# A change to a kernel

A Trainium2 kernel in raw Bass. Each change is traced through the code before it is run; then its result is given, and at the end why.

## The inputs

The reference program's inputs, by name, type and shape:

~~~text
x: float32 [2, 1024, 288]
cond_1152: float32 [2, 288]
L0_cond_P: float32 [288, 64]
L0_cond_W: float32 [2016, 288]
L0_cond_b: float32 [2016]
L1_cond_w_mod: float32 [288, 1728]
L1_cond_b_mod: float32 [1728]
L1_cond_w_qkv: float32 [288, 864]
L1_cond_b_qkv: float32 [864]
L1_cond_g_q: float32 [18]
L1_cond_g_k: float32 [18]
L1_cond_w_proj: float32 [288, 288]
L1_cond_b_proj: float32 [288]
L1_cond_w1: float32 [288, 1152]
L1_cond_b1: float32 [1152]
L1_cond_w2: float32 [1152, 288]
L1_cond_b2: float32 [288]
~~~

## The kernel

This version passes the check below. Parts that the changes do not touch are left out, as marked.

~~~python
from contextlib import ExitStack
import numpy as np
import concourse.bass as bass
from concourse import mybir
F32 = mybir.dt.float32
F16 = mybir.dt.float16
ALU = mybir.AluOpType
ACT = mybir.ActivationFunctionType
AX = mybir.AxisListType
B, T, H = 2, 1024, 288
D = 64
NH, HD = 16, 18
MLP = 4 * H
P128 = 128
TILES = T // P128
NT = B * TILES
KC = 96
NC = H // KC
HG = 4
GROUPS = B * NH // HG
GW = HG * HD
PARTS = 3
ROWS = 64
HP = HG // 2
PV_LAG = 2
EPS = 1e-6
LAG = 8
SQUARINGS = 8
TAYLOR = 6
ROUNDS = SQUARINGS + TAYLOR
FF = MLP // P128
CH = 256
CHUNKS = B * T // CH
SH_MSA, SC_MSA, G_MSA, SH_MLP, SC_MLP, G_MLP = range(6)
T_AFTER = {9: 0, 12: 1}
O_AFTER = 3
# ... lines 37 to 49 left out
RING_PAIRS, RING_LEN = ring_units()
RING_AT = {p: (kind, n) for pair in RING_PAIRS for kind, n, p in pair}
def build(nc, x, cond_t, P, P_t, W_fold, b_fold, w_mod, b_mod_cols, b_mod, w_qkv, b_qkv, g_q, g_k,
          w_proj, b_proj, w1, b1_cols, w2, b2, out):
    with ExitStack() as ctx:
        def sb(name, shape, dt=F32):
            return ctx.enter_context(nc.sbuf_tensor(name, shape, dt))
        def sem(name):
            return ctx.enter_context(nc.semaphore(name))
        ps = ctx.enter_context(nc.psum_tensor("ps", [P128, 8, 512], F32))
        ident = sb("ident", [P128, P128])
        ident16 = sb("ident16", [P128, P128], F16)
        neg_half = sb("neg_half", [P128, 32])
        x_sb = sb("x_sb", [P128, NT, H])
        o_tok = sb("o_tok", [P128, GROUPS, TILES, GW])
        w_proj_sb = sb("w_proj_sb", [KC, NC, H])
# ... lines 66 to 71 left out
        var_eps = sb("var_eps", [P128, 2])
        rstd = sb("rstd", [P128, 2])
        xn = sb("xn", [P128, H])
        x_cur = sb("x_cur", [P128, 2, H])
        eps_layer = sb("eps_layer", [P128, 1])
        eps_head = sb("eps_head", [P128, 32])
        bias_row = sb("bias_row", [P128, 3 * H])
        g_row = sb("g_row", [P128, H])
        qkn = sb("qkn", [P128, GROUPS, TILES, 2, HG, HD])
        v_all = sb("v_all", [P128, GROUPS, TILES, HG, HD])
        arena1 = sb("arena1", [P128, 8192])
        w_qkv_sb = arena1[0:KC, 0:NC * 3 * H].rearrange("p (c n) -> p c n", c=NC)
        z0_all = arena1[0:D, 2592:2592 + NT * P128].rearrange("p (t k) -> p t k", t=NT)
        xT = arena1[0:KC, 4640:4640 + 2 * NC * P128].rearrange("p (j c k) -> p j c k", j=2, c=NC)
        qk_c = arena1[:, 5408:5408 + 2 * H].rearrange("p (a f) -> p a f", a=2)
        qk_sq = arena1[:, 5984:5984 + 2 * H].rearrange("p (a f) -> p a f", a=2)
        k_g = arena1[:, 6560:6560 + H]
        head_ssq = arena1[:, 6848:6848 + 32]
        head_var = arena1[:, 6880:6880 + 32]
        head_rstd = arena1[:, 6912:6912 + 32]
        z_slot = arena1[0:D, 6944:6944 + 2 * P128].rearrange("p (j k) -> p j k", j=2)
        Y = arena1[0:D, 7200:7200 + B * H].rearrange("p (b f) -> p b f", b=B)
        prob = arena1[:, :].rearrange("p (s q) -> p s q", s=8)
        arena2 = sb("arena2", [P128, 11328])
        Wf = arena2[0:KC, 0:NC * 2048].rearrange("p (c n) -> p c n", c=NC)
        w_mod_sb = arena2[0:KC, 6144:6144 + NC * 6 * H].rearrange("p (c n) -> p c n", c=NC)
        qk_op = arena2[:, 0:4096].bitcast(F16).rearrange("p (s a h t) -> p s a h t", s=2, a=2, h=HP)
        qk_split = arena2[:, 4096:6144].bitcast(F16).rearrange("p (t a h r) -> p t a h r", t=TILES, a=2, h=HG)
        hid = arena2[:, 0:FF * CH].rearrange("p (m t) -> p m t", m=FF)
        xn2T = arena2[0:KC, 2304:2304 + NC * CH].rearrange("p (c t) -> p c t", c=NC)
# ... lines 102 to 129 left out
        bf = sb("bf", [32, D])
# ... lines 131 to 153 left out
        X = qk_mem[0:D, 256:768].rearrange("p (s m j) -> p s m j", s=2, m=4)
        FW = qk_mem[0:D, 768:896].rearrange("p (b j) -> p b j", b=B)
# ... lines 156 to 165 left out
        v_dram = nc.dram_tensor("v_scratch", [B, 4, 512], F32).ap()
# ... lines 167 to 180 left out
        hx_psum, hx_ready, z0_psum, z0_ready = sem("hx_psum"), sem("hx_ready"), sem("z0_psum"), sem("z0_ready")
        mod_psum, modrow_ready, modT_psum, modcol_ready = sem("mod_psum"), sem("modrow_ready"), sem("modT_psum"), sem("modcol_ready")
        gate_psum, gate_ready, wsum_ready, wscale, wcen_ready, rows_ready = (
            sem("gate_psum"), sem("gate_ready"), sem("wsum_ready"), sem("wscale"), sem("wcen_ready"), sem("rows_ready"))
        zslot_ready = [sem(f"zslot_ready{j}") for j in range(2)]
        xkept = [sem(f"xkept{j}") for j in range(2)]
        rot_ready, xrot_ready, stats_ready, mv_ready = sem("rot_ready"), sem("xrot_ready"), sem("stats_ready"), sem("mv_ready")
        vareps_ready, rstd_ready, xn_ready, xT_psum, xT_ready = sem("vareps_ready"), sem("rstd_ready"), sem("xn_ready"), sem("xT_psum"), sem("xT_ready")
        qkv_psum = [sem(f"qkv_psum{j}") for j in range(2)]
        qkv_used = [sem(f"qkv_used{j}") for j in range(2)]
        qkc_ready, sq_ready, ssq_ready, kg_ready, hvar_ready, hrstd_ready, qkn_ready = (
            sem("qkc_ready"), sem("sq_ready"), sem("ssq_ready"), sem("kg_ready"), sem("hvar_ready"), sem("hrstd_ready"), sem("qkn_ready"))
        split_h, split_ready = sem("split_h"), sem("split_ready")
        t_psum, op_ready, s_ready, exp_done, pv_done = sem("t_psum"), sem("op_ready"), sem("s_ready"), sem("exp_done"), sem("pv_done")
        vop_set, vop_ready, oacc_ready, oT_psum, den_ready, o_ready = (
# ... lines 196 to 207 left out
        block = ctx.enter_context(nc.Block())
        def wait(eng, s, value):
            if not isinstance(value, int) or value > 0:
                eng.wait_ge(s, value)
        def pairs_of(eng, body):
            half = TILES // 2
            for b in range(B):
                with eng.Fori(0, half - 1) as i:
                    body(half * b + i, TILES * b + 2 * i, b, b)
                body(half * (b + 1) - 1, TILES * (b + 1) - 2, b, b + 1 if b + 1 < B else None)
        @block.sync
        def _(sp):
            sp.dma_start(P_sb[:, :, :], P.rearrange("(c p) d -> p c d", p=KC)).then_inc(p_loaded, 16)
            sp.dma_start(P_top[:, :], P[0:D, :]).then_inc(p_loaded, 16)
            sp.dma_start(cond_sb[:, :, :], cond_t.rearrange("(c p) b -> p c b", p=KC)).then_inc(cond_loaded, 16)
            for b in range(B):
                sp.dma_start(x_sb[:, TILES * b:TILES * b + TILES, :],
                             x[b].rearrange("(t p) f -> p t f", p=P128)).then_inc(x_loaded, 16)
            sp.dma_start(Wf, W_fold.rearrange("(c p) n -> p c n", p=KC)).then_inc(wf_loaded, 16)
            sp.dma_start(bf[:, :], b_fold).then_inc(wf_loaded, 16)
            sp.dma_start(Pt_sb[:, :], P_t).then_inc(wf_loaded, 16)
            sp.dma_start(w_qkv_sb, w_qkv.rearrange("(c p) n -> p c n", p=KC)).then_inc(wqkv_loaded, 16)
            sp.dma_start(bias_row[:, :], b_qkv.partition_broadcast(P128)).then_inc(wqkv_loaded, 16)
            sp.dma_start(w_mod_sb, w_mod.rearrange("(c p) n -> p c n", p=KC)).then_inc(mod_loaded, 16)
            sp.dma_start(bm_col, b_mod_cols).then_inc(mod_loaded, 16)
            for row, g in ((gq_row, g_q), (gk_row, g_k)):
                sp.dma_start(row.rearrange("p (h d) -> p h d", d=HD),
                             g.partition_broadcast(NH).partition_broadcast(P128)).then_inc(row_loaded, 16)
            for r, blk in enumerate((G_MSA, G_MLP)):
                sp.dma_start(bm_row[:, r, :], b_mod[H * blk:H * blk + H].partition_broadcast(P128)).then_inc(row_loaded, 16)
            for r, bias in enumerate((b_proj, b2)):
                sp.dma_start(bo_row[:, r, :], bias.partition_broadcast(P128)).then_inc(row_loaded, 16)
            sp.dma_start(w_proj_sb[:, :, :], w_proj.rearrange("(c p) n -> p c n", p=KC)).then_inc(proj_loaded, 16)
            sp.dma_start(b1_sb[:, :], b1_cols).then_inc(proj_loaded, 16)
            sp.wait_ge(vsb_ready, 1)
            for b in range(B):
                sp.dma_start(v_dram[b], v_sb[b:b + 97:32, :]).then_inc(v_stored, 16)
            sp.wait_ge(v_stored, 16 * B)
            sp.dma_start(fold, v_dram.rearrange("b g (r j) -> (g r) b j", j=D)).then_inc(fold_loaded, 16)
            sp.wait_ge(split_ready, 4 * (GROUPS // 2))
            sp.dma_start(w1_sb, w1.rearrange("(c p) n -> p c n", p=KC)).then_inc(w1_loaded, 16)
            sp.wait_ge(split_ready, 4 * GROUPS)
            sp.dma_start(w2_sb, w2.rearrange("(m p) n -> p m n", p=P128)).then_inc(w2_loaded, 16)
            out_t = out.rearrange("b (c j p) f -> (b c) p j f", p=P128, j=2)
            with sp.Fori(0, CHUNKS) as c:
                for j in range(2):
                    sp.wait_ge(y_ready[j], c + 1)
                    sp.dma_start(out_t[bass.ds(c, 1), :, j, :].rearrange("c p f -> p (c f)"), y_out[:, j, :]).then_inc(y_stored[j], 16)
            for j in range(2):
                sp.wait_ge(y_stored[j], 16 * CHUNKS)
        @block.gpsimd
        def _(pool):
            n_const = 0
            def step(ins):
                nonlocal n_const
                n_const += 1
                ins.then_inc(const_step, 1)
                pool.wait_ge(const_step, n_const)
            def select(ap, op, fill, base, pattern, mult):
                return pool.affine_select(out=ap, in_=ap, compare_op=op, fill=fill, base=base, pattern=pattern,
                                          channel_multiplier=mult)
# ... lines 269 to 301 left out
            def diagonal_rsqrt():
                nonlocal n_rs
                n_rs += 1
                pool.wait_ge(diag_ready, n_rs)
                pool.tensor_tensor(diag_rs[:, :], diag[:, :], neg_half[0:D, 0:1], ALU.pow).then_inc(diagrs_ready, 1)
# ... lines 307 to 322 left out
            for part, mask in ((v_up, fold_up), (v_low, fold_low)):
                pool.tensor_tensor(part, fold_b, mask[:, :].unsqueeze(1).broadcast_to([32, B, D]), ALU.mult).then_inc(vparts_ready, 1)
            pool.wait_ge(row_loaded, 16 * 6)
            pool.tensor_tensor(g_row[:, :], gq_row, gk_row, ALU.mult).then_inc(rows_ready, 1)
            pool.wait_ge(rows_ready, 1)
            pool.tensor_scalar(g_row[:, :], g_row[:, :], float(HD), None, ALU.mult).then_inc(rows_ready, 1)
            for _ in range(4):
                diagonal_rsqrt()
            pool.wait_ge(gate_ready, 4)
            for r in range(2):
                for b in range(B):
                    pool.tensor_tensor(gate_bias[:, r, b, :], gate[:, r, b, :], bo_row[:, r, :], ALU.mult).then_inc(rows_ready, 1)
            def layer_rstd(n, j):
                pool.wait_ge(mv_ready, n + 1)
                pool.tensor_tensor(var_eps[:, 0:1], mean_var[:, 0, 1:2], eps_layer[:, :], ALU.add).then_inc(vareps_ready, 1)
                pool.wait_ge(vareps_ready, n + 1)
                pool.tensor_tensor(rstd[:, 0:1], var_eps[:, 0:1], neg_half[:, 0:1], ALU.pow).then_inc(rstd_ready, 1)
                pool.tensor_copy(x_sb[:, bass.ds(n, 1), :].rearrange("p t f -> p (t f)"), x_cur[:, j, :]).then_inc(xkept[j], 1)
            def heads(n):
                pool.wait_ge(qkc_ready, 2 * n + 2)
                wait(pool, qkn_ready, 2 * n)
                pool.tensor_tensor(k_g, qk_c[:, 1, :], g_row[:, :], ALU.mult).then_inc(kg_ready, 1)
                pool.wait_ge(ssq_ready, n + 1)
                pool.tensor_tensor(head_var, head_ssq, eps_head[:, :], ALU.add).then_inc(hvar_ready, 1)
                pool.wait_ge(hvar_ready, n + 1)
                pool.tensor_tensor(head_rstd, head_var, neg_half[:, :], ALU.pow).then_inc(hrstd_ready, 1)
            layer_rstd(0, 0)
            def pair_a(pair, n0, b, b_next):
                layer_rstd(n0 + 1, 1)
                heads(n0)
                if b_next is not None:
                    layer_rstd(n0 + 2, 0)
                heads(n0 + 1)
            pairs_of(pool, pair_a)
            pool.memset(v_op[:, :, :, :, HD:HD + 1], 1.0).then_inc(vop_set, 1)
            pool.memset(v_op[:, :, :, :, HD + 1:32], 0.0).then_inc(vop_set, 1)
            pool.memset(qk_split[:, :, :, :, PARTS * HD:ROWS], 0.0).then_inc(vop_set, 1)
            def copy_v(g, par):
                wait(pool, pv_done, 16 * g)
                pool.tensor_copy(v_op[:, par, :, :, 0:HD].rearrange("p t h d -> p (t h) d"),
                                 v_all[:, bass.ds(g, 1), :, :, :].rearrange("p g t h d -> p (g t h) d")).then_inc(vop_ready, 1)
            pool.wait_ge(qkn_ready, 2 * NT)
            pool.wait_ge(qkv_used[1], NT // 2)
            copy_v(0, 0)
            copy_v(1, 1)
            with pool.Fori(0, GROUPS // 2 - 1) as i:
# ... lines 369 to 372 left out
            def c_inputs(n, j, b):
                t = n - TILES * b
                wait(pool, oT2_psum, n - 1)
                pool.tensor_copy(o_row[:, j, :].rearrange("p (g f) -> p g f", g=4),
                                 o_tok[:, 4 * b:4 * b + 4, bass.ds(t, 1), :].rearrange("p g t f -> p g (t f)")).then_inc(orow_ready, 1)
                wait(pool, x2_ready, n - 1)
                pool.tensor_tensor(x_gb[:, j, :], x_sb[:, bass.ds(n, 1), :].rearrange("p t f -> p (t f)"),
                                   gate_bias[:, 0, b, :], ALU.add).then_inc(xgb_ready, 1)
            def c_rstd(n, j):
                pool.wait_ge(mv2_ready, n + 1)
                pool.tensor_tensor(var_eps[:, j:j + 1], mean_var[:, j, 1:2], eps_layer[:, :], ALU.add).then_inc(vareps2_ready, 1)
                pool.wait_ge(vareps2_ready, n + 1)
                pool.tensor_tensor(rstd[:, j:j + 1], var_eps[:, j:j + 1], neg_half[:, 0:1], ALU.pow).then_inc(rstd2_ready, 1)
            def c_out_residual(c_no, n, j, b):
                wait(pool, y_ready[j], c_no)
                pool.tensor_tensor(x_gb2[:, j, :], x_cur[:, j, :],
                                   gate_bias[:, 1, b, :], ALU.add).then_inc(xgb2_ready[j], 1)
            def c_front(n0, b):
                for j in range(2):
                    c_inputs(n0 + j, j, b)
                for j in range(2):
                    c_rstd(n0 + j, j)
            pool.wait_ge(o_ready, GROUPS)
            c_front(0, 0)
            def chunk_c(c_no, n0, b, b_next):
                for j in range(2):
                    c_out_residual(c_no, n0 + j, j, b)
                if b_next is not None:
                    c_front(n0 + 2, b_next)
            pairs_of(pool, chunk_c)
        @block.scalar
        def _(act):
            act.wait_ge(cond_loaded, 16)
            act.activation(ex[:, :, :], cond_sb[:, :, :], ACT.Exp, scale=-1.0).then_inc(silu_step, 1)
            def head_tile(n):
                act.wait_ge(hx_psum, n + 1)
                act.activation(xT_head[:, n % 2, :, :], ps[0:KC, 5, 0:NC * P128].rearrange("p (c k) -> p c k", c=NC),
                               ACT.Copy).then_inc(hx_ready, 1)
                act.wait_ge(z0_psum, n + 1)
                act.activation(z0_all[:, n, :], ps[0:D, 6, 0:P128], ACT.Copy).then_inc(z0_ready, 1)
# ... lines 413 to 425 left out
            def expm_round(n):
                j = TAYLOR - n
                act.wait_ge(xp_ready, n + 1)
                act.activation(X[:, n % 2, :, :], ps[0:D, 3 + (n + 1) % 2, 0:4 * D].rearrange("p (m j) -> p m j", m=4),
                               ACT.Copy, scale=1.0 / j if j > 1 else 1.0).then_inc(x_ready, 1)
            for n in range(4):
                expm_round(n)
            act.wait_ge(mod_psum, 1)
            act.activation(mod_row[:, 0, :], ps[:, 5, 0:H], ACT.Copy).then_inc(modrow_ready, 1)
            act.activation(mod_row[0:64, 1, :], ps[0:64, 6, 0:H], ACT.Copy).then_inc(modrow_ready, 1)
            for n in range(4, ROUNDS):
                expm_round(n)
            act.wait_ge(k_psum, 1)
            act.activation(FW, ps[0:D, 3, 0:B * D].rearrange("p (b j) -> p b j", b=B), ACT.Copy).then_inc(k_ready, 1)
            act.wait_ge(k_psum, 2)
            act.activation(Kt, ps[0:D, 4, 0:B * D].rearrange("p (b j) -> p b j", b=B), ACT.Copy).then_inc(k_ready, 1)
            for b in range(B):
                act.wait_ge(k_psum, 3 + b)
                act.activation(Y[:, b, :], ps[0:D, 5 + b, 0:H], ACT.Copy).then_inc(k_ready, 1)
            def fill_z(n, j):
                wait(act, rot_ready, n - 1)
                act.activation(z_slot[:, j, :], z0_all[:, bass.ds(n, 1), :].rearrange("p t k -> p (t k)"),
                               ACT.Copy).then_inc(zslot_ready[j], 1)
            act.wait_ge(z0_ready, NT)
            fill_z(0, 0)
            fill_z(1, 1)
            def tile_a(pair, n, j, b, fill):
                act.wait_ge(xT_psum, n + 1)
                wait(act, qkv_psum[j], 3 * pair)
                for c in range(NC):
                    ins = act.activation(xT[:, j, c, :], ps[0:KC, 1, P128 * c:P128 * c + P128], ACT.Identity,
                                         scale=mod_col[:, SC_MSA, c, b:b + 1], bias=mod_col[:, SH_MSA, c, b:b + 1])
                ins.then_inc(xT_ready, 1)
                if fill:
                    fill_z(n + 2, j)
                act.wait_ge(qkc_ready, 2 * n + 2)
                wait(act, ssq_ready, n)
                act.activation(qk_sq, qk_c, ACT.Square).then_inc(sq_ready, 1)
            act.wait_ge(modcol_ready, 3)
            def pair_a(pair, n0, b, b_next):
                for j in range(2):
                    tile_a(pair, n0 + j, j, b, b_next is not None)
            pairs_of(act, pair_a)
            def exp_unit(g, u):
                act.wait_ge(s_ready, 32 * g + u + 1)
                wait(act, pv_done, 16 * g + u // 2 - 3)
                act.activation(prob[:, u % 8, :], ps[:, 2 * slot_of(u):2 * slot_of(u) + 2, :].rearrange("p a q -> p (a q)"),
                               ACT.Exp, scale=HD ** -0.5).then_inc(exp_done, 1)
            def slot_of(u):
                return next(p for pair in RING_PAIRS for kind, n, p in pair if (kind, n) == ("S", u)) % 3
            def group_b(g):
                for u in range(32):
                    exp_unit(g, u)
# ... lines 479 to 483 left out
            def c_turn_o(n, j):
                act.wait_ge(oT2_psum, n + 1)
                wait(act, proj_ready, n - 1)
                act.activation(oT2[:, j, :, :], ps[0:KC, 0, 0:NC * P128].rearrange("p (c k) -> p c k", c=NC),
                               ACT.Copy).then_inc(oT2_ready, 1)
            def c_turn_x(n, j, b):
                act.wait_ge(xT2_psum, n + 1)
                for c in range(NC):
                    ins = act.activation(xn2T[:, c, P128 * j:P128 * j + P128], ps[0:KC, 2, P128 * c:P128 * c + P128], ACT.Identity,
                                         scale=mod_col[:, SC_MLP, c, b:b + 1], bias=mod_col[:, SH_MLP, c, b:b + 1])
                ins.then_inc(xT2_ready, 1)
# ... lines 495 to 509 left out
        def _(pe):
            Z, M, N = ps[:, 0, :], ps[:, 1, :], ps[:, 2, :]
# ... lines 512 to 519 left out
            def update_z(k):
                pe.wait_ge(zrow_ready, k + 1)
                pe.wait_ge(zcol_ready, k + 1)
                pe.matmul(Z[0:D, k + 1:k + 1 + D], z_col[:, :], z_row[:, k + 1:k + 1 + D], start=False, stop=False,
                          skip_group_check=True).then_inc(z_ready, 1)
            def update_mn(k):
                pe.wait_ge(w_ready, k + 1)
                pe.wait_ge(c_ready, k + 1)
                pe.matmul(M[0:D, k + 1:D], m_col[:, k % 2, :], w_row[:, k % 2, k + 1:D], start=False, stop=False,
                          skip_group_check=True).then_inc(m_ready, 1)
                pe.matmul(N[0:D, k + 1:D], w_row[:, k % 2, :], m_col[:, k % 2, k + 1:D], start=False, stop=False,
                          skip_group_check=True).then_inc(n_ready, 1)
            def head_turn(n):
                if n == 0:
                    pe.wait_ge(x_loaded, 32)
                wait(pe, hx_ready, n)
                for c in range(NC):
                    mm = pe.transpose(ps[0:KC, 5, P128 * c:P128 * c + P128], x_sb[:, n, KC * c:KC * c + KC], ident[:, :])
                mm.then_inc(hx_psum, 1)
            def head_z0(n):
                pe.wait_ge(hx_ready, n + 1)
                wait(pe, z0_ready, n)
                for c in range(NC):
                    mm = pe.matmul(ps[0:D, 6, 0:P128], P_sb[:, c, :], xT_head[:, n % 2, c, :], start=(c == 0), stop=(c == NC - 1))
                mm.then_inc(z0_psum, 1)
# ... lines 545 to 552 left out
            def lower_half():
                pe.wait_ge(vparts_ready, 2)
                for b in range(B):
                    mm = pe.matmul(ps[0:D, 4, 32 * b:32 * b + 32], v_low[:, b, :], flip[0:32, 32:64], start=True, stop=True)
                mm.then_inc(lowT_psum, 1)
# ... lines 558 to 591 left out
            def modulation_columns():
                pe.wait_ge(modrow_ready, 2)
                for c in range(NC):
                    pe.transpose(ps[0:KC, 7, P128 * c:P128 * c + P128], mod_row[:, 0, KC * c:KC * c + KC], ident[:, :])
                    mm = pe.transpose(ps[0:KC, 6, P128 * c:P128 * c + 64], mod_row[0:64, 1, KC * c:KC * c + KC], ident[0:64, 0:64])
                mm.then_inc(modT_psum, 1)
            def gate_rows(r, b):
                wait(pe, gate_ready, 2 * r + b)
                if r == 0:
                    mm = pe.matmul(ps[:, 5, 0:H], ident[:, 64 + b:65 + b].broadcast_to([P128, P128]), mod_row[:, 0, :], start=True, stop=True)
                else:
                    mm = pe.matmul(ps[:, 5, 0:H], ident[0:64, 32 + b:33 + b].broadcast_to([64, P128]), mod_row[0:64, 1, :], start=True, stop=True)
                mm.then_inc(gate_psum, 1)
# ... lines 605 to 627 left out
            E = X[:, (ROUNDS - 1) % 2, :, :]
# ... lines 629 to 637 left out
            for b in range(B):
                pe.matmul(ps[0:D, 5 + b, 0:H], Kt[:, b, :], Pt_sb[:, :], start=True, stop=True).then_inc(k_psum, 1)
            pe.wait_ge(k_ready, 4)
            def rotate(n, j, b, uses):
                pe.wait_ge(zslot_ready[j], uses + 1)
                wait(pe, xrot_ready, n)
                pe.matmul(ps[:, 0, 0:H], z_slot[:, j, :], Y[:, b, :], start=True, stop=True).then_inc(rot_ready, 1)
            def turn(n):
                pe.wait_ge(xn_ready, n + 1)
                wait(pe, xT_ready, n)
                for c in range(NC):
                    mm = pe.transpose(ps[0:KC, 1, P128 * c:P128 * c + P128], xn[:, KC * c:KC * c + KC], ident[:, :])
                mm.then_inc(xT_psum, 1)
            def qkv(n, j, uses):
                pe.wait_ge(xT_ready, n + 1)
                wait(pe, qkv_used[j], uses)
                for a in range(3):
                    for c in range(NC):
                        mm = pe.matmul(ps[:, 2 + 3 * j + a, 0:H], xT[:, j, c, :], w_qkv_sb[:, c, H * a:H * a + H],
                                       start=(c == 0), stop=(c == NC - 1))
                    mm.then_inc(qkv_psum[j], 1)
            pe.wait_ge(wcen_ready, NC)
            pe.wait_ge(modcol_ready, 3)
            rotate(0, 0, 0, 0)
            def pair_a(pair, n0, b, b_next):
                turn(n0)
                rotate(n0 + 1, 1, b, pair)
                qkv(n0, 0, pair)
                turn(n0 + 1)
                if b_next is not None:
                    rotate(n0 + 2, 0, b_next, pair + 1)
                qkv(n0 + 1, 1, pair)
            pairs_of(pe, pair_a)
            def bank(slot, a):
                return ps[:, 2 * slot + a, :]
            def slot_free(g, p, before, after):
                back = (p - 3) % RING_LEN
                while back not in RING_AT or back < p and (
                        RING_AT[back][0] == "O" and not before or RING_AT[back][0] == "T" and not after):
                    back = (back - 3) % RING_LEN
                kind, n = RING_AT[back]
                of = g if back < p else g - 1
                if kind == "S":
                    wait(pe, exp_done, 32 * of + n + 1)
                elif kind == "T":
                    wait(pe, op_ready, HP * of + HP + n + 1)
                else:
                    wait(pe, o_ready, of)
# ... lines 686 to 714 left out
            def turn_o(g, slot):
                pe.wait_ge(oacc_ready, 2 * g + 2)
                for t in range(TILES):
                    mm = pe.transpose(bank(slot, t // 4)[:, P128 * (t % 4):P128 * (t % 4) + P128], o_acc[:, P128 * t:P128 * t + P128],
                                      ident[:, :])
                mm.then_inc(oT_psum, 1)
# ... lines 721 to 750 left out
            def c_turn_o(n, j):
                pe.wait_ge(orow_ready, n + 1)
                wait(pe, oT2_ready, n)
                for c in range(NC):
                    mm = pe.transpose(ps[0:KC, 0, P128 * c:P128 * c + P128], o_row[:, j, KC * c:KC * c + KC], ident[:, :])
                mm.then_inc(oT2_psum, 1)
            def c_project(n, j):
                pe.wait_ge(oT2_ready, n + 1)
                wait(pe, gated_ready, n)
                for c in range(NC):
                    mm = pe.matmul(ps[:, 1, 0:H], oT2[:, j, c, :], w_proj_sb[:, c, :], start=(c == 0), stop=(c == NC - 1))
                mm.then_inc(proj_ready, 1)
            def c_turn_x(n):
                pe.wait_ge(xn2_ready, n + 1)
                wait(pe, xT2_ready, n)
                for c in range(NC):
                    mm = pe.transpose(ps[0:KC, 2, P128 * c:P128 * c + P128], xn[:, KC * c:KC * c + KC], ident[:, :])
                mm.then_inc(xT2_psum, 1)
# ... lines 769 to 811 left out
        def _(dve):
            Z, M, N = ps[:, 0, :], ps[:, 1, :], ps[:, 2, :]
# ... lines 814 to 817 left out
            def read_diagonal():
                dve.tensor_tensor_reduce(out=junk[:, :], in0=Z[0:D, 0:D], in1=ident[0:D, 0:D], scale=1.0, scalar=0.0,
                                         op0=ALU.mult, op1=ALU.add, accum_out=diag[:, :]).then_inc(diag_ready, 1)
            def scale_r(j):
                dve.wait_ge(diagrs_ready, j + 1)
                wait(dve, w_ready, LAG * j)
                dve.tensor_scalar(R_half[:, :], Z[0:D, 0:D], diag_rs[:, 0:1], 0.5, ALU.mult, ALU.mult).then_inc(r_ready, 1)
# ... lines 825 to 857 left out
            def weight_sum(c):
                if c == 0:
                    dve.wait_ge(wqkv_loaded, 32)
                w = w_qkv_sb[:, c, 0:2 * H] if c < NC else bias_row[:, 0:2 * H]
                dve.tensor_reduce(w_sum[:, c, :] if c < NC else b_sum, w.rearrange("p (h d) -> p h d", d=HD), AX.X,
                                  ALU.add).then_inc(wsum_ready, 1)
# ... lines 864 to 874 left out
            def gate_rows(r, b):
                dve.wait_ge(gate_psum, 2 * r + b + 1)
                if r == b == 0:
                    dve.wait_ge(row_loaded, 16 * 6)
                dve.tensor_tensor(gate[:, r, b, :], ps[:, 5, 0:H], bm_row[:, r, :], ALU.add).then_inc(gate_ready, 1)
# ... lines 880 to 893 left out
            dve.tensor_tensor_reduce(out=junk[:, :], in0=signs[:, :], in1=ident[0:D, 0:D], scale=-2.0, scalar=0.0,
                                     op0=ALU.mult, op1=ALU.add, accum_out=sign_of[:, :]).then_inc(sign_ready, 1)
            dve.wait_ge(sign_ready, 1)
            dve.tensor_scalar(Winv[:, :], Z[0:D, D:2 * D], diag_rs[:, 0:1], sign_of[:, 0:1], ALU.mult, ALU.mult).then_inc(winv_ready, 1)
            def tile_of(n):
                return x_sb[:, bass.ds(n, 1), :].rearrange("p t f -> p (t f)")
            def layer_stats(n, j, uses):
                dve.wait_ge(rot_ready, n + 1)
                wait(dve, xkept[j], uses)
                dve.tensor_tensor(x_cur[:, j, :], ps[:, 0, 0:H], tile_of(n), ALU.add).then_inc(xrot_ready, 1)
                dve.wait_ge(xrot_ready, n + 1)
                dve.bn_stats(stats[:, :], x_cur[:, j, :]).then_inc(stats_ready, 1)
            def mean_and_variance():
                dve.bn_aggr(mean_var[:, 0, :], stats[:, :]).then_inc(mv_ready, 1)
            def normalise(n, j):
                dve.wait_ge(rstd_ready, n + 1)
                wait(dve, xT_psum, n)
                dve.tensor_scalar(xn[:, :], x_cur[:, j, :], mean_var[:, 0, 0:1], rstd[:, 0:1], ALU.subtract, ALU.mult).then_inc(xn_ready, 1)
            def biases(n, t, j, b, uses, stats_of):
                wait(dve, sq_ready, n)
                wait(dve, kg_ready, n)
                wait(dve, qkn_ready, 2 * n)
                for a in range(2):
                    if a == 0 and stats_of is not None:
                        dve.wait_ge(stats_ready, stats_of + 1)
                    dve.wait_ge(qkv_psum[j], 3 * uses + a + 1)
                    dve.tensor_tensor(qk_c[:, a, :], ps[:, 2 + 3 * j + a, 0:H], bias_row[:, H * a:H * a + H], ALU.add).then_inc(qkc_ready, 1)
                    if a == 0 and stats_of is not None:
                        mean_and_variance()
                dve.wait_ge(qkv_psum[j], 3 * uses + 3)
                dve.tensor_tensor(v_all[:, 4 * b:4 * b + 4, bass.ds(t, 1), :, :].rearrange("p g t h d -> p g (t h d)"),
                                  ps[:, 4 + 3 * j, 0:H].rearrange("p (g f) -> p g f", g=4),
                                  bias_row[:, 2 * H:3 * H].rearrange("p (g f) -> p g f", g=4), ALU.add).then_inc(qkv_used[j], 1)
            def head_norms(n, t, b):
                dve.wait_ge(sq_ready, n + 1)
                dve.tensor_reduce(head_ssq, qk_sq.rearrange("p a (h d) -> p (a h) d", d=HD), AX.X, ALU.add).then_inc(ssq_ready, 1)
                dve.wait_ge(hrstd_ready, n + 1)
                dve.wait_ge(kg_ready, n + 1)
                for a, src in ((0, qk_c[:, 0, :]), (1, k_g)):
                    dve.tensor_tensor(qkn[:, 4 * b:4 * b + 4, bass.ds(t, 1), a, :, :].rearrange("p g t h d -> p g (t h) d"),
                                      src.rearrange("p (g h d) -> p g h d", g=4, h=HG),
                                      head_rstd[:, 16 * a:16 * a + 16].rearrange("p (g h) -> p g h", g=4).unsqueeze(3)
                                      .broadcast_to([P128, 4, HG, HD]), ALU.mult).then_inc(qkn_ready, 1)
            layer_stats(0, 0, 0)
            dve.wait_ge(stats_ready, 1)
            mean_and_variance()
            normalise(0, 0)
            dve.wait_ge(wcen_ready, NC + 1)
            def pair_a(pair, n0, b, b_next):
                t0 = n0 - TILES * b
                layer_stats(n0 + 1, 1, pair)
                biases(n0, t0, 0, b, pair, n0 + 1)
                normalise(n0 + 1, 1)
                head_norms(n0, t0, b)
                if b_next is not None:
                    layer_stats(n0 + 2, 0, pair + 1)
                biases(n0 + 1, t0 + 1, 1, b, pair, n0 + 2 if b_next is not None else None)
                if b_next is not None:
                    normalise(n0 + 2, 0)
                head_norms(n0 + 1, t0 + 1, b)
            pairs_of(dve, pair_a)
            def split_qk(g):
                src = qkn[:, bass.ds(g, 1), :, :, :, :].rearrange("p g t a h d -> p (g t) a h d")
                part = [qk_split[:, :, :, :, HD * r:HD * r + HD] for r in range(PARTS)]
                wait(dve, t_psum, HP * g)
                for a in range(2):
                    dve.tensor_copy(part[0][:, :, a], src[:, :, a]).then_inc(split_h, 1)
                for a, low, high in ((0, 2, 1), (1, 1, 2)):
                    dve.wait_ge(split_h, 2 * g + 1 + a)
                    dve.tensor_tensor(part[low][:, :, a], src[:, :, a], part[0][:, :, a], ALU.subtract).then_inc(split_ready, 1)
                    dve.tensor_copy(part[high][:, :, a], part[0][:, :, a]).then_inc(split_ready, 1)
            def read_operands(g, par, h, slot):
                dve.wait_ge(t_psum, HP * g + h + 1)
                for a in range(2):
                    ins = dve.tensor_copy(qk_op[:, par, a, h, :], ps[:, 2 * slot + a, :].bitcast(F16))
                ins.then_inc(op_ready, 1)
            def read_output(g):
                for a in range(2):
                    dve.wait_ge(pv_done, 16 * g + 15 + a)
                    if a == 0:
                        wait(dve, oT_psum, g)
                    dve.tensor_copy(o_acc[:, 512 * a:512 * a + 512], ps[:, 6 + a, :]).then_inc(oacc_ready, 1)
# ... lines 976 to 1004 left out
            def c_gate(n, b, stats_of):
                dve.wait_ge(proj_ready, n + 1)
                wait(dve, x2_ready, n)
                if stats_of is not None:
                    dve.wait_ge(stats2_ready, stats_of + 1)
                dve.tensor_tensor(gated, ps[:, 1, 0:H], gate[:, 0, b, :], ALU.mult).then_inc(gated_ready, 1)
# ... lines 1011 to 1017 left out
            def c_mean_and_variance(j):
                dve.bn_aggr(mean_var[:, j, :], stats[:, :]).then_inc(mv2_ready, 1)
            def c_normalise(n, j, stats_of):
                dve.wait_ge(rstd2_ready, n + 1)
                wait(dve, xT2_psum, n)
                if stats_of is not None:
                    dve.wait_ge(stats2_ready, stats_of + 1)
                dve.tensor_scalar(xn[:, :], x_cur[:, j, :], mean_var[:, j, 0:1], rstd[:, j:j + 1], ALU.subtract, ALU.mult).then_inc(xn2_ready, 1)
# ... lines 1026 to 1042 left out
            def chunk_c(c_no, n0, b, b_next):
                if b_next is not None:
                    c_front(n0 + 2, b_next, c_no + 1)
                for j in range(2):
                    c_result(n0 + j, j, b, c_no)
# ... lines 1048 to 1057 left out
def kernel(**inputs):
# ... lines 1059 to 1062 left out
    W = np.concatenate([a["L0_cond_W"], np.zeros((1, H), a["L0_cond_W"].dtype)])
# ... lines 1064 to 1087 left out
    args = [nc.dram_tensor(k, v.shape, mybir.dt.from_np(v.dtype), kind="ExternalInput").ap() for k, v in arrays.items()]
    out = nc.dram_tensor("out", (B, T, H), F32, kind="ExternalOutput").ap()
# ... lines 1090 to 1093 left out
~~~

## The check

Each version is built for the chip and then run in the instruction-level simulator with its race detector on. The run must end, and the outputs must be finite and agree with the reference within bounds. A version can fail by a data race, a semaphore race, a deadlock, NaN or inf, wrong values, a read of memory that it has not written, or a refusal by the build. The simulator fills memory that was never written with NaN and refuses most reads of bytes that still belong to an earlier tile.

## Change 1, to the kernel above

~~~diff
--- before.py
+++ after.py
@@ -59,7 +59,7 @@
         ps = ctx.enter_context(nc.psum_tensor("ps", [P128, 8, 512], F32))
         ident = sb("ident", [P128, P128])
         ident16 = sb("ident16", [P128, P128], F16)
-        neg_half = sb("neg_half", [P128, 32])
+        neg_half = sb("neg_half", [P128, 1])
         x_sb = sb("x_sb", [P128, NT, H])
         o_tok = sb("o_tok", [P128, GROUPS, TILES, GW])
         w_proj_sb = sb("w_proj_sb", [KC, NC, H])
@@ -74,7 +74,7 @@
         xn = sb("xn", [P128, H])
         x_cur = sb("x_cur", [P128, 2, H])
         eps_layer = sb("eps_layer", [P128, 1])
-        eps_head = sb("eps_head", [P128, 32])
+        eps_head = sb("eps_head", [P128, 1])
         bias_row = sb("bias_row", [P128, 3 * H])
         g_row = sb("g_row", [P128, H])
         qkn = sb("qkn", [P128, GROUPS, TILES, 2, HG, HD])
@@ -83,11 +83,10 @@
         w_qkv_sb = arena1[0:KC, 0:NC * 3 * H].rearrange("p (c n) -> p c n", c=NC)
         z0_all = arena1[0:D, 2592:2592 + NT * P128].rearrange("p (t k) -> p t k", t=NT)
         xT = arena1[0:KC, 4640:4640 + 2 * NC * P128].rearrange("p (j c k) -> p j c k", j=2, c=NC)
-        qk_c = arena1[:, 5408:5408 + 2 * H].rearrange("p (a f) -> p a f", a=2)
         qk_sq = arena1[:, 5984:5984 + 2 * H].rearrange("p (a f) -> p a f", a=2)
         k_g = arena1[:, 6560:6560 + H]
         head_ssq = arena1[:, 6848:6848 + 32]
-        head_var = arena1[:, 6880:6880 + 32]
+        head_sd = arena1[:, 6880:6880 + 32]
         head_rstd = arena1[:, 6912:6912 + 32]
         z_slot = arena1[0:D, 6944:6944 + 2 * P128].rearrange("p (j k) -> p j k", j=2)
         Y = arena1[0:D, 7200:7200 + B * H].rearrange("p (b f) -> p b f", b=B)
@@ -95,6 +94,7 @@
         arena2 = sb("arena2", [P128, 11328])
         Wf = arena2[0:KC, 0:NC * 2048].rearrange("p (c n) -> p c n", c=NC)
         w_mod_sb = arena2[0:KC, 6144:6144 + NC * 6 * H].rearrange("p (c n) -> p c n", c=NC)
+        qk_c = arena2[:, 0:4 * H].rearrange("p (j a f) -> p j a f", j=2, a=2)
         qk_op = arena2[:, 0:4096].bitcast(F16).rearrange("p (s a h t) -> p s a h t", s=2, a=2, h=HP)
         qk_split = arena2[:, 4096:6144].bitcast(F16).rearrange("p (t a h r) -> p t a h r", t=TILES, a=2, h=HG)
         hid = arena2[:, 0:FF * CH].rearrange("p (m t) -> p m t", m=FF)
@@ -182,14 +182,11 @@
         mod_psum, modrow_ready, modT_psum, modcol_ready = sem("mod_psum"), sem("modrow_ready"), sem("modT_psum"), sem("modcol_ready")
         gate_psum, gate_ready, wsum_ready, wscale, wcen_ready, rows_ready = (
             sem("gate_psum"), sem("gate_ready"), sem("wsum_ready"), sem("wscale"), sem("wcen_ready"), sem("rows_ready"))
-        zslot_ready = [sem(f"zslot_ready{j}") for j in range(2)]
-        xkept = [sem(f"xkept{j}") for j in range(2)]
+        zslot_ready, xkept, qkv_psum, qkv_used = sem("zslot_ready"), sem("xkept"), sem("qkv_psum"), sem("qkv_used")
         rot_ready, xrot_ready, stats_ready, mv_ready = sem("rot_ready"), sem("xrot_ready"), sem("stats_ready"), sem("mv_ready")
         vareps_ready, rstd_ready, xn_ready, xT_psum, xT_ready = sem("vareps_ready"), sem("rstd_ready"), sem("xn_ready"), sem("xT_psum"), sem("xT_ready")
-        qkv_psum = [sem(f"qkv_psum{j}") for j in range(2)]
-        qkv_used = [sem(f"qkv_used{j}") for j in range(2)]
-        qkc_ready, sq_ready, ssq_ready, kg_ready, hvar_ready, hrstd_ready, qkn_ready = (
-            sem("qkc_ready"), sem("sq_ready"), sem("ssq_ready"), sem("kg_ready"), sem("hvar_ready"), sem("hrstd_ready"), sem("qkn_ready"))
+        qkc_ready, sq_ready, ssq_ready, kg_ready, hsd_ready, hrstd_ready, qkn_ready = (
+            sem("qkc_ready"), sem("sq_ready"), sem("ssq_ready"), sem("kg_ready"), sem("hsd_ready"), sem("hrstd_ready"), sem("qkn_ready"))
         split_h, split_ready = sem("split_h"), sem("split_ready")
         t_psum, op_ready, s_ready, exp_done, pv_done = sem("t_psum"), sem("op_ready"), sem("s_ready"), sem("exp_done"), sem("pv_done")
         vop_set, vop_ready, oacc_ready, oT_psum, den_ready, o_ready = (
@@ -215,6 +212,17 @@
                 with eng.Fori(0, half - 1) as i:
                     body(half * b + i, TILES * b + 2 * i, b, b)
                 body(half * (b + 1) - 1, TILES * (b + 1) - 2, b, b + 1 if b + 1 < B else None)
+        def tiles_of(eng, step):
+            def batches(t):
+                return {d: (t + d) // TILES if 0 <= t + d < NT else None for d in range(-1, 3)}
+            for b in range(B):
+                for t in (0, 1):
+                    step(TILES * b + t, t, batches(TILES * b + t))
+                with eng.Fori(0, TILES // 2 - 2) as i:
+                    for j in range(2):
+                        step(TILES * b + 2 * i + (2 + j), j, batches(TILES * b + 2))
+                for t in (TILES - 2, TILES - 1):
+                    step(TILES * b + t, t % 2, batches(TILES * b + t))
         @block.sync
         def _(sp):
             sp.dma_start(P_sb[:, :, :], P.rearrange("(c p) d -> p c d", p=KC)).then_inc(p_loaded, 16)
@@ -337,23 +345,15 @@
                 pool.tensor_tensor(var_eps[:, 0:1], mean_var[:, 0, 1:2], eps_layer[:, :], ALU.add).then_inc(vareps_ready, 1)
                 pool.wait_ge(vareps_ready, n + 1)
                 pool.tensor_tensor(rstd[:, 0:1], var_eps[:, 0:1], neg_half[:, 0:1], ALU.pow).then_inc(rstd_ready, 1)
-                pool.tensor_copy(x_sb[:, bass.ds(n, 1), :].rearrange("p t f -> p (t f)"), x_cur[:, j, :]).then_inc(xkept[j], 1)
-            def heads(n):
+                pool.tensor_copy(x_sb[:, bass.ds(n, 1), :].rearrange("p t f -> p (t f)"), x_cur[:, j, :]).then_inc(xkept, 1)
+            layer_rstd(0, 0)
+            def step_a(n, j, batch):
+                if batch[1] is not None:
+                    layer_rstd(n + 1, 1 - j)
                 pool.wait_ge(qkc_ready, 2 * n + 2)
                 wait(pool, qkn_ready, 2 * n)
-                pool.tensor_tensor(k_g, qk_c[:, 1, :], g_row[:, :], ALU.mult).then_inc(kg_ready, 1)
-                pool.wait_ge(ssq_ready, n + 1)
-                pool.tensor_tensor(head_var, head_ssq, eps_head[:, :], ALU.add).then_inc(hvar_ready, 1)
-                pool.wait_ge(hvar_ready, n + 1)
-                pool.tensor_tensor(head_rstd, head_var, neg_half[:, :], ALU.pow).then_inc(hrstd_ready, 1)
-            layer_rstd(0, 0)
-            def pair_a(pair, n0, b, b_next):
-                layer_rstd(n0 + 1, 1)
-                heads(n0)
-                if b_next is not None:
-                    layer_rstd(n0 + 2, 0)
-                heads(n0 + 1)
-            pairs_of(pool, pair_a)
+                pool.tensor_tensor(k_g, qk_c[:, j, 1, :], g_row[:, :], ALU.mult).then_inc(kg_ready, 1)
+            tiles_of(pool, step_a)
             pool.memset(v_op[:, :, :, :, HD:HD + 1], 1.0).then_inc(vop_set, 1)
             pool.memset(v_op[:, :, :, :, HD + 1:32], 0.0).then_inc(vop_set, 1)
             pool.memset(qk_split[:, :, :, :, PARTS * HD:ROWS], 0.0).then_inc(vop_set, 1)
@@ -362,7 +362,7 @@
                 pool.tensor_copy(v_op[:, par, :, :, 0:HD].rearrange("p t h d -> p (t h) d"),
                                  v_all[:, bass.ds(g, 1), :, :, :].rearrange("p g t h d -> p (g t h) d")).then_inc(vop_ready, 1)
             pool.wait_ge(qkn_ready, 2 * NT)
-            pool.wait_ge(qkv_used[1], NT // 2)
+            pool.wait_ge(qkv_used, NT)
             copy_v(0, 0)
             copy_v(1, 1)
             with pool.Fori(0, GROUPS // 2 - 1) as i:
@@ -445,27 +445,35 @@
             def fill_z(n, j):
                 wait(act, rot_ready, n - 1)
                 act.activation(z_slot[:, j, :], z0_all[:, bass.ds(n, 1), :].rearrange("p t k -> p (t k)"),
-                               ACT.Copy).then_inc(zslot_ready[j], 1)
-            act.wait_ge(z0_ready, NT)
-            fill_z(0, 0)
-            fill_z(1, 1)
-            def tile_a(pair, n, j, b, fill):
+                               ACT.Copy).then_inc(zslot_ready, 1)
+            def modulate(n, j, b):
                 act.wait_ge(xT_psum, n + 1)
-                wait(act, qkv_psum[j], 3 * pair)
+                wait(act, qkv_psum, 3 * n - 3)
                 for c in range(NC):
                     ins = act.activation(xT[:, j, c, :], ps[0:KC, 1, P128 * c:P128 * c + P128], ACT.Identity,
                                          scale=mod_col[:, SC_MSA, c, b:b + 1], bias=mod_col[:, SH_MSA, c, b:b + 1])
                 ins.then_inc(xT_ready, 1)
-                if fill:
+            def head_deviation(n):
+                act.wait_ge(ssq_ready, n + 1)
+                wait(act, hrstd_ready, n)
+                act.activation(head_sd, head_ssq, ACT.Sqrt, bias=eps_head[:, :]).then_inc(hsd_ready, 1)
+            act.wait_ge(z0_ready, NT)
+            for n in range(2):
+                fill_z(n, n)
+            act.wait_ge(modcol_ready, 3)
+            modulate(0, 0, 0)
+            def step_a(n, j, batch):
+                if batch[-1] is not None:
+                    head_deviation(n - 1)
+                if batch[2] is not None:
                     fill_z(n + 2, j)
+                if batch[1] is not None:
+                    modulate(n + 1, 1 - j, batch[1])
                 act.wait_ge(qkc_ready, 2 * n + 2)
                 wait(act, ssq_ready, n)
-                act.activation(qk_sq, qk_c, ACT.Square).then_inc(sq_ready, 1)
-            act.wait_ge(modcol_ready, 3)
-            def pair_a(pair, n0, b, b_next):
-                for j in range(2):
-                    tile_a(pair, n0 + j, j, b, b_next is not None)
-            pairs_of(act, pair_a)
+                act.activation(qk_sq, qk_c[:, j, :, :], ACT.Square).then_inc(sq_ready, 1)
+            tiles_of(act, step_a)
+            head_deviation(NT - 1)
             def exp_unit(g, u):
                 act.wait_ge(s_ready, 32 * g + u + 1)
                 wait(act, pv_done, 16 * g + u // 2 - 3)
@@ -638,8 +646,8 @@
             for b in range(B):
                 pe.matmul(ps[0:D, 5 + b, 0:H], Kt[:, b, :], Pt_sb[:, :], start=True, stop=True).then_inc(k_psum, 1)
             pe.wait_ge(k_ready, 4)
-            def rotate(n, j, b, uses):
-                pe.wait_ge(zslot_ready[j], uses + 1)
+            def rotate(n, j, b):
+                pe.wait_ge(zslot_ready, n + 1)
                 wait(pe, xrot_ready, n)
                 pe.matmul(ps[:, 0, 0:H], z_slot[:, j, :], Y[:, b, :], start=True, stop=True).then_inc(rot_ready, 1)
             def turn(n):
@@ -648,26 +656,26 @@
                 for c in range(NC):
                     mm = pe.transpose(ps[0:KC, 1, P128 * c:P128 * c + P128], xn[:, KC * c:KC * c + KC], ident[:, :])
                 mm.then_inc(xT_psum, 1)
-            def qkv(n, j, uses):
+            def qkv(n, j, a):
+                for c in range(NC):
+                    mm = pe.matmul(ps[:, 2 + 3 * j + a, 0:H], xT[:, j, c, :], w_qkv_sb[:, c, H * a:H * a + H],
+                                   start=(c == 0), stop=(c == NC - 1))
+                mm.then_inc(qkv_psum, 1)
+            pe.wait_ge(wcen_ready, NC)
+            rotate(0, 0, 0)
+            turn(0)
+            rotate(1, 1, 0)
+            def step_a(n, j, batch):
                 pe.wait_ge(xT_ready, n + 1)
-                wait(pe, qkv_used[j], uses)
-                for a in range(3):
-                    for c in range(NC):
-                        mm = pe.matmul(ps[:, 2 + 3 * j + a, 0:H], xT[:, j, c, :], w_qkv_sb[:, c, H * a:H * a + H],
-                                       start=(c == 0), stop=(c == NC - 1))
-                    mm.then_inc(qkv_psum[j], 1)
-            pe.wait_ge(wcen_ready, NC)
-            pe.wait_ge(modcol_ready, 3)
-            rotate(0, 0, 0, 0)
-            def pair_a(pair, n0, b, b_next):
-                turn(n0)
-                rotate(n0 + 1, 1, b, pair)
-                qkv(n0, 0, pair)
-                turn(n0 + 1)
-                if b_next is not None:
-                    rotate(n0 + 2, 0, b_next, pair + 1)
-                qkv(n0 + 1, 1, pair)
-            pairs_of(pe, pair_a)
+                wait(pe, qkv_used, n - 1)
+                qkv(n, j, 0)
+                qkv(n, j, 1)
+                if batch[1] is not None:
+                    turn(n + 1)
+                if batch[2] is not None:
+                    rotate(n + 2, j, batch[2])
+                qkv(n, j, 2)
+            tiles_of(pe, step_a)
             def bank(slot, a):
                 return ps[:, 2 * slot + a, :]
             def slot_free(g, p, before, after):
@@ -897,9 +905,9 @@
             dve.tensor_scalar(Winv[:, :], Z[0:D, D:2 * D], diag_rs[:, 0:1], sign_of[:, 0:1], ALU.mult, ALU.mult).then_inc(winv_ready, 1)
             def tile_of(n):
                 return x_sb[:, bass.ds(n, 1), :].rearrange("p t f -> p (t f)")
-            def layer_stats(n, j, uses):
+            def rotated(n, j):
                 dve.wait_ge(rot_ready, n + 1)
-                wait(dve, xkept[j], uses)
+                wait(dve, xkept, n - 1)
                 dve.tensor_tensor(x_cur[:, j, :], ps[:, 0, 0:H], tile_of(n), ALU.add).then_inc(xrot_ready, 1)
                 dve.wait_ge(xrot_ready, n + 1)
                 dve.bn_stats(stats[:, :], x_cur[:, j, :]).then_inc(stats_ready, 1)
@@ -909,49 +917,56 @@
                 dve.wait_ge(rstd_ready, n + 1)
                 wait(dve, xT_psum, n)
                 dve.tensor_scalar(xn[:, :], x_cur[:, j, :], mean_var[:, 0, 0:1], rstd[:, 0:1], ALU.subtract, ALU.mult).then_inc(xn_ready, 1)
-            def biases(n, t, j, b, uses, stats_of):
-                wait(dve, sq_ready, n)
-                wait(dve, kg_ready, n)
-                wait(dve, qkn_ready, 2 * n)
-                for a in range(2):
-                    if a == 0 and stats_of is not None:
-                        dve.wait_ge(stats_ready, stats_of + 1)
-                    dve.wait_ge(qkv_psum[j], 3 * uses + a + 1)
-                    dve.tensor_tensor(qk_c[:, a, :], ps[:, 2 + 3 * j + a, 0:H], bias_row[:, H * a:H * a + H], ALU.add).then_inc(qkc_ready, 1)
-                    if a == 0 and stats_of is not None:
-                        mean_and_variance()
-                dve.wait_ge(qkv_psum[j], 3 * uses + 3)
+            def bias_qk(n, j, a):
+                dve.wait_ge(qkv_psum, 3 * n + a + 1)
+                if a == 0:
+                    wait(dve, qkn_ready, 2 * n - 2)
+                dve.tensor_tensor(qk_c[:, j, a, :], ps[:, 2 + 3 * j + a, 0:H], bias_row[:, H * a:H * a + H], ALU.add).then_inc(qkc_ready, 1)
+            def bias_v(n, t, j, b):
+                dve.wait_ge(qkv_psum, 3 * n + 3)
                 dve.tensor_tensor(v_all[:, 4 * b:4 * b + 4, bass.ds(t, 1), :, :].rearrange("p g t h d -> p g (t h d)"),
                                   ps[:, 4 + 3 * j, 0:H].rearrange("p (g f) -> p g f", g=4),
-                                  bias_row[:, 2 * H:3 * H].rearrange("p (g f) -> p g f", g=4), ALU.add).then_inc(qkv_used[j], 1)
-            def head_norms(n, t, b):
+                                  bias_row[:, 2 * H:3 * H].rearrange("p (g f) -> p g f", g=4), ALU.add).then_inc(qkv_used, 1)
+            def square_sums(n):
                 dve.wait_ge(sq_ready, n + 1)
                 dve.tensor_reduce(head_ssq, qk_sq.rearrange("p a (h d) -> p (a h) d", d=HD), AX.X, ALU.add).then_inc(ssq_ready, 1)
+            def head_norms(n, t, j, b):
+                dve.wait_ge(hsd_ready, n + 1)
+                wait(dve, qkn_ready, 2 * n)
+                dve.reciprocal(head_rstd, head_sd).then_inc(hrstd_ready, 1)
                 dve.wait_ge(hrstd_ready, n + 1)
                 dve.wait_ge(kg_ready, n + 1)
-                for a, src in ((0, qk_c[:, 0, :]), (1, k_g)):
+                for a, src in ((0, qk_c[:, j, 0, :]), (1, k_g)):
                     dve.tensor_tensor(qkn[:, 4 * b:4 * b + 4, bass.ds(t, 1), a, :, :].rearrange("p g t h d -> p g (t h) d"),
                                       src.rearrange("p (g h d) -> p g h d", g=4, h=HG),
                                       head_rstd[:, 16 * a:16 * a + 16].rearrange("p (g h) -> p g h", g=4).unsqueeze(3)
                                       .broadcast_to([P128, 4, HG, HD]), ALU.mult).then_inc(qkn_ready, 1)
-            layer_stats(0, 0, 0)
+            rotated(0, 0)
             dve.wait_ge(stats_ready, 1)
             mean_and_variance()
             normalise(0, 0)
             dve.wait_ge(wcen_ready, NC + 1)
-            def pair_a(pair, n0, b, b_next):
-                t0 = n0 - TILES * b
-                layer_stats(n0 + 1, 1, pair)
-                biases(n0, t0, 0, b, pair, n0 + 1)
-                normalise(n0 + 1, 1)
-                head_norms(n0, t0, b)
-                if b_next is not None:
-                    layer_stats(n0 + 2, 0, pair + 1)
-                biases(n0 + 1, t0 + 1, 1, b, pair, n0 + 2 if b_next is not None else None)
-                if b_next is not None:
-                    normalise(n0 + 2, 0)
-                head_norms(n0 + 1, t0 + 1, b)
-            pairs_of(dve, pair_a)
+            def step_a(n, j, batch):
+                before, after = batch[-1], batch[1]
+                if after is not None:
+                    rotated(n + 1, 1 - j)
+                    dve.wait_ge(stats_ready, n + 2)
+                if before is not None:
+                    bias_v(n - 1, n - 1 - TILES * before, 1 - j, before)
+                if after is not None:
+                    mean_and_variance()
+                if before is not None:
+                    square_sums(n - 1)
+                bias_qk(n, j, 0)
+                if after is not None:
+                    normalise(n + 1, 1 - j)
+                if before is not None:
+                    head_norms(n - 1, n - 1 - TILES * before, 1 - j, before)
+                bias_qk(n, j, 1)
+            tiles_of(dve, step_a)
+            bias_v(NT - 1, TILES - 1, 1, B - 1)
+            square_sums(NT - 1)
+            head_norms(NT - 1, TILES - 1, 1, B - 1)
             def split_qk(g):
                 src = qkn[:, bass.ds(g, 1), :, :, :, :].rearrange("p g t a h d -> p (g t) a h d")
                 part = [qk_split[:, :, :, :, HD * r:HD * r + HD] for r in range(PARTS)]
~~~

### Trace

1. Hunks in order.
- `neg_half` and `eps_head` shrink from [128,32] to [128,1].
- `qk_c` leaves arena1 5408:5984, gains two slots j, and moves to arena2 0:1152. `head_var` becomes `head_sd` at arena1 6880:6912.
- `zslot_ready`, `xkept`, `qkv_psum` and `qkv_used` become single semaphores. `hsd_ready` replaces `hvar_ready`.
- `tiles_of` is added beside `pairs_of`.
- Pool: `heads` is gone and, of its work, `step_a` keeps only `k_g`. The tail waits `qkv_used` >= NT.
- Activation: `modulate`, `head_deviation` (Sqrt with bias `eps_head`) and a new step order.
- PE: `qkv` is split by a, `turn(n+1)` and `rotate(n+2)` go before the a=2 part, and the `modcol_ready` wait is gone.
- DVE: `rotated`, `bias_qk`, `bias_v`, `square_sums`, and `head_norms` with a reciprocal, lagging by one tile.

2. `tiles_of` with TILES=8, NT=16. For b=0: n=0,1; then Fori(0,2) gives 2,3,4,5; then 6,7. For b=1: 8,9; 10..13; 14,15. In the loop `batches(8b+2)` serves n up to 8b+5. There d=2 reaches 8b+7 and d=-1 starts at 8b+1, so the batch is right for all four. n=6 gives batch[2]=1, n=7 gives batch[1]=1, n=8 gives batch[-1]=0 with t=7, n=14 has batch[2] None, and n=15 has both None. Slots alternate because TILES is even. Indexing is sound.

3. Are the new operands legal? Sqrt reads `head_ssq` [128,32] in SBUF with a [128,1] fp32 bias; the Trainium skill's ScalarE page allows a per-partition bias pointer and func(scale*in+bias). The reciprocal is on DVE, SBUF to SBUF. The value stays 1/sqrt(ssq+eps), `g_row` unchanged. All printed uses of `neg_half` take column 0:1. The fills of both constants are in left-out lines without a hunk. Pool waits each `step` of its constants, then feeds DVE through `rstd_ready`, so the fill precedes `ssq_ready` and ACT's read.

4. Does `qk_c` in arena2 0:1152 hit live data? `Wf` there is read by PE in the head. The first writer, `bias_qk(0,0,0)`, waits `qkv_psum` >= 1, from a later PE matmul; matmuls complete in program order. `w_mod_sb` begins at 6144 and `qk_split` at 4096. `qk_op` 0:4096 is written in phase B by DVE, after `head_norms(15)` waited `kg_ready` 16 and `square_sums(15)` waited `sq_ready` 16, so Pool's and ACT's reads are over. `hid` and `xn2T` belong to the last phase. Other arena2 views may be in left-out lines. Printed head reads by Pool and DVE precede this write by the `rstd_ready` and `xn_ready` chain.

5. `qk_c` reuse: tile n overwrites n-2. `bias_qk(n,j,0)` waits `qkn_ready` >= 2n-2, so for n=2 it is 2: `head_norms(0)` has finished both products. That call waited `kg_ready` >= 1, and `square_sums(0)` before it waited `sq_ready` >= 1. All three readers are covered. The same-engine read of `qk_c[:, j, 0]` follows `kg_ready` >= n+1, which Pool raises only after `qkc_ready` >= 2n+2.

6. Head buffers.
- `qk_sq`: Square(n) waits `ssq_ready` >= n.
- `head_ssq`: `square_sums(n)` follows `head_norms(n-1)`, which waited `hsd_ready` >= n.
- `head_sd`: Sqrt(n) waits `hrstd_ready` >= n, so the old reciprocal has read it; the new reciprocal waits `hsd_ready` >= n+1.
- `head_rstd`: the reciprocal waits `qkn_ready` >= 2n and the products wait `hrstd_ready` >= n+1. The skill's vector page warns that DVE order alone leaves a stale read; this wait answers it.
- `k_g`: Pool waits `qkn_ready` >= 2n.

7. Layer buffers.
- `z_slot`: `fill_z(n+2)` waits `rot_ready` >= n+1, exactly rotate(n). PE waits `zslot_ready` >= n+1.
- `x_cur`: `rotated(n)` waits `xkept` >= n-1, meaning tile n-2 is copied. Its `normalise(n-2)` is finished too, because rotate(n) follows turn(n-1), which waited `xn_ready` >= n.
- `stats`: the write waits for rot n+1, which follows turn(n-1) and thus the previous aggregate. The aggregate waits `stats_ready` >= n+2 inside step n, the right number for tile n+1.
- `mean_var`, `rstd`: normalise(n) is complete before rotate(n+1), so both rewrites for tile n+1 come later.
- `xn`: normalise(n+1) waits `xT_psum` >= n+1.
- `xT`: modulate(n) waits `qkv_psum` >= 3n-3. At n=2 that is 3, all of qkv(0); at n=15 it is 42, all of qkv(13).

8. PSUM. Bank 0: rotate(n) waits `xrot_ready` >= n. Bank 1: turn(n) waits `xT_ready` >= n. Banks 2-4 and 5-7: qkv(n) waits `qkv_used` >= n-1. `bias_v(n-2)` raises it after both `bias_qk(n-2)` reads on the FIFO DVE, so three banks are free. `start=(c == 0)` stays within each bank's own group.

9. Does dropping PE's `modcol_ready` wait open banks 6 and 7? The first qkv waits `xT_ready` >= 1, and ACT reaches modulate(0) only after `act.wait_ge(modcol_ready, 3)`. Banks 5-7 are first rewritten by qkv(1), later still. The `Y` reads are covered by `k_ready` 4. turn(0) on bank 1 waits `xn_ready` 1, past DVE's head work. rotate(0) on bank 0 no longer has the `modcol_ready` wait before it; DVE's `Winv` read of Z raises `winv_ready`, whose PE wait is left out and has no hunk. `Winv` feeds later head matmuls, so the `k_ready` 4 wait lies behind it.

10. Deadlock, first trip. ACT fills both slots and PE does rotate(0). DVE rotates, aggregates and normalises 0, with Pool supplying `rstd`. PE does turn(0) and rotate(1), with `xrot_ready` 1 met. ACT modulates 0. Step 0: PE qkv a=0,1; DVE rotated(1), mean, bias_qk(0,0), normalise(1); PE turn(1). ACT fills slot 0 at `rot_ready` 1 and PE does rotate(2), then a=2. DVE bias_qk(0,1) frees Pool's `k_g` and ACT's Square.

11. Middle trip, n=4. DVE rotated(5) needs rotate(5), issued in PE step 3. bias_v(3) needs `qkv_psum` 12, at the end of PE step 3, whose turn(4) needs normalise(4) from DVE step 3. square_sums(3) needs Square(3), ACT step 3, after modulate(4). PE's qkv(4) needs `qkv_used` 3, bias_v(2) in DVE step 3. head_norms(3) needs Sqrt(3), the first act of ACT step 4 after square_sums(3). No edge points backward.

12. Last trip. n=15 skips rotated, normalise, turn and rotate. DVE takes bias_v(14), square_sums(14), bias_qk, head_norms(14), then the tail does tile 15. Square(15) waits `ssq_ready` 15 and Sqrt(15) waits 16. Totals are `qkn_ready` 32, `qkv_psum` 48, `qkv_used` 16. Pool's closing waits of 32 and 16 match.

13. Does Pool leaving earlier hurt its memsets? `qk_split` padding lies at arena2 4096:6144, clear of `qk_c`. `v_op`'s placement is not printed; it lives beside `qk_op` and `prob`, so it cannot overlap 0:4096 of arena2 or arena1. `copy_v` keeps its waits. `prob` overwrites arena1 only after `s_ready`, itself behind `split_ready` and the last `head_norms`.

14. Each merged semaphore has one incrementing engine with counts in program order, so no wait has two fillers. Forecast: a pass. The riskiest new access is the `qk_c` slot rewrite in arena2, closed by `wait(dve, qkn_ready, 2 * n - 2)` with `kg_ready` and `sq_ready` behind it. The residual doubt is in left-out arena2 views and constant fills.

Verdict before the run: it passes the check (chance of passing: 88 in 100).

### Result

The version passed the check.

## Why change 1 passed

A near version was refused by the build:

~~~text
AssertionError: ran out of SBUF while allocating tensor bf (dt.float32[32, 64]); need 256B, have 96B (base=229248, top=229344)
  line 1105, in kernel: build(nc, *args, out)
  line 130, in build: bf = sb("bf", [32, D])
  line 56, in sb: return ctx.enter_context(nc.sbuf_tensor(name, shape, dt))
~~~

From that version to this one:

~~~diff
--- before.py
+++ after.py
@@ -73,5 +73,4 @@
         rstd = sb("rstd", [P128, 2])
         xn = sb("xn", [P128, H])
-        qk_c = sb("qk_c", [P128, 2, 2, H])
         x_cur = sb("x_cur", [P128, 2, H])
         eps_layer = sb("eps_layer", [P128, 1])
@@ -96,4 +95,5 @@
         Wf = arena2[0:KC, 0:NC * 2048].rearrange("p (c n) -> p c n", c=NC)
         w_mod_sb = arena2[0:KC, 6144:6144 + NC * 6 * H].rearrange("p (c n) -> p c n", c=NC)
+        qk_c = arena2[:, 0:4 * H].rearrange("p (j a f) -> p j a f", j=2, a=2)
         qk_op = arena2[:, 0:4096].bitcast(F16).rearrange("p (s a h t) -> p s a h t", s=2, a=2, h=HP)
         qk_split = arena2[:, 4096:6144].bitcast(F16).rearrange("p (t a h r) -> p t a h r", t=TILES, a=2, h=HG)
@@ -215,5 +215,5 @@
         def tiles_of(eng, step):
             def batches(t):
-                return {d: (t + d) // TILES if 0 <= t + d < NT else None for d in range(-1, 4)}
+                return {d: (t + d) // TILES if 0 <= t + d < NT else None for d in range(-1, 3)}
             for b in range(B):
                 for t in (0, 1):
@@ -459,6 +459,6 @@
                 act.activation(head_sd, head_ssq, ACT.Sqrt, bias=eps_head[:, :]).then_inc(hsd_ready, 1)
             act.wait_ge(z0_ready, NT)
-            for n in range(3):
-                fill_z(n, n % 2)
+            for n in range(2):
+                fill_z(n, n)
             act.wait_ge(modcol_ready, 3)
             modulate(0, 0, 0)
@@ -466,8 +466,8 @@
                 if batch[-1] is not None:
                     head_deviation(n - 1)
+                if batch[2] is not None:
+                    fill_z(n + 2, j)
                 if batch[1] is not None:
                     modulate(n + 1, 1 - j, batch[1])
-                if batch[3] is not None:
-                    fill_z(n + 3, 1 - j)
                 act.wait_ge(qkc_ready, 2 * n + 2)
                 wait(act, ssq_ready, n)
~~~

The fragile place is `qk_c`, which doubles from [2, H] to [2, 2, H]: 4 × 288 × 4 = 4608 B per partition. The near version took it as its own tensor, `qk_c = sb("qk_c", [P128, 2, 2, H])`, and the build stopped at `bf = sb("bf", [32, D])`: "need 256B, have 96B". The new line `qk_c = arena2[:, 0:4 * H]` allocates nothing. On the message's figures, `bf` then finds 96 + 4608 = 4704 B. The kernel before the change kept `qk_c` inside `arena1`, so it cost no space there either. The rule, an allocation must fit the remaining SBUF, comes from the message.

The alias must also be safe in time. Words 0:1152 lie under `Wf` and `qk_op`, and clear of `qk_split` (4096:6144) and `w_mod_sb` (from 6144). The first write waits for `qkv_psum`, after the head's matmuls. Slot reuse waits `wait(dve, qkn_ready, 2 * n - 2)`, behind `kg_ready` and `sq_ready`. `head_norms(NT - 1, TILES - 1, 1, B - 1)` precedes the DVE writes to `qk_op`. The near message shows only the space fault; a version with these waits removed is not run.

On a chip. No chip run of this version is shown, and a pass in the simulator leaves that open.

The trace in hindsight. Steps 4 and 5 decided it: they place `qk_c` in words 0:1152 of `arena2` and close its writers and readers. One gap remains: no step treats SBUF space, the fault of the near version, though step 1 records that the constants shrink and `qk_c` moves between arenas, so the printed allocations only fall. Step 3 rested on left-out constant fills, step 4 on possible left-out `arena2` views, step 9 on a left-out `winv_ready` wait, and step 13 on the unprinted place of `v_op` and a left-out `s_ready` chain. The pass settles these for the simulator.

To carry over. When a change double-buffers a scratch tensor in a nearly full SBUF, check whether it is a new allocation or a view of an arena; for a view, check that the earlier tenant's readers finish before its first write and its own readers finish before the next tenant's first write.
